# A change to a kernel

A Trainium2 kernel in Tile for eight cores. Each change is traced through the code before it is run; then its result is given, and at the end why.

## The inputs

From the reference program:

~~~python
kernel_name = 'mk_xattn_ffn_d2_seqx_r8_2cc354'
~~~

The reference program's inputs, by name, type and shape, before any split over the cores:

~~~text
x: bfloat16 [2, 512, 128]
ctx_1024: bfloat16 [2, 77, 128]
L0_xattn_Wq: bfloat16 [128, 128]
L0_xattn_bq: bfloat16 [128]
L0_xattn_Wk: bfloat16 [128, 128]
L0_xattn_bk: bfloat16 [128]
L0_xattn_Wv: bfloat16 [128, 128]
L0_xattn_bv: bfloat16 [128]
L0_xattn_scale: bfloat16 [1, 1, 128]
L0_ffn_Wr: bfloat16 [8, 128]
L0_ffn_W1: bfloat16 [8, 512, 128]
L0_ffn_W2: bfloat16 [8, 128, 256]
L1_xattn_Wq: bfloat16 [128, 128]
L1_xattn_Wkv: bfloat16 [128, 256]
L1_ffn_W1: bfloat16 [512, 128]
L1_ffn_b1: bfloat16 [512]
L1_ffn_W2: bfloat16 [128, 512]
L1_ffn_b2: bfloat16 [128]
~~~

## The kernel

This version passes the check below.

~~~python
from concourse import bass, masks, mybir
F32 = mybir.dt.float32
BF = mybir.dt.bfloat16
I16 = mybir.dt.int16
ACT = mybir.ActivationFunctionType
ALU = mybir.AluOpType
AX = mybir.AxisListType
ENG = mybir.EngineType
J = 77
CORES = ("core_a", "core_b", "hbm")
def input_shard_spec():
    return {
        "x": ("core_a", ("core_b", "hbm"), None),
        "ctx_1024": ("core_a", None, None),
        "L0_ffn_W1": (CORES, None, None),
        "L0_ffn_W2": (CORES, None, None),
    }
def kernel(tc, ins, outs):
    nc = tc.nc
    V, S, PE, G_, SP = nc.vector, nc.scalar, nc.tensor, nc.gpsimd, nc.sync
    out = outs[0]
    PSUM = bass.MemoryType.PSUM
    with (
        tc.tile_pool(name="sb", bufs=1) as sb,
        tc.tile_pool(name="ps", bufs=2, space=PSUM) as ps,
        tc.manual_schedule(engines={ENG.PE, ENG.DVE, ENG.Activation, ENG.Pool, ENG.SP}),
    ):
        def T(shape, dt=BF, name=None):
            return sb.tile(list(shape), dt, name=name)
        def P(tag, shape=(128, 512), dt=F32):
            return ps.tile(list(shape), dt, name="p_" + tag, tag=tag)
        def cols(name, k):
            return T([128, k], F32, name=name)
        w1a = T([128, 2, 8, 256], name="w1a")
        w2a = T([128, 2, 8, 128], name="w2a")
        every = T([128, 8, 128], name="every")
        body(tc, nc, ins, out, T, P, cols, w1a, w2a, every)
def body(tc, nc, ins, out, T, P, cols, w1a, w2a, every):
    V, S, PE, G_, SP = nc.vector, nc.scalar, nc.tensor, nc.gpsimd, nc.sync
    sc = T([128, 1], name="sc")
    wz = T([128, 128], name="wz")
    ident = T([128, 128], name="ident")
    V.memset(wz[:], 0.0)
    V.memset(ident[:], 1.0)
    bkc = T([128, 1], name="bkc")
    bvb = T([128, 128], name="bvb")
    G_.dma_start(out=sc[:], in_=ins["L0_xattn_scale"][0].rearrange("a d -> d a"))
    G_.dma_start(out=bkc[:], in_=ins["L0_xattn_bk"][:].unsqueeze(1))
    G_.affine_select(out=ident[:], in_=ident[:], pattern=[[-1, 128]], compare_op=ALU.is_equal, fill=0.0,
                     base=0, channel_multiplier=1)
    G_.dma_start(out=bvb[:J], in_=ins["L0_xattn_bv"][:].unsqueeze(0).to_broadcast([J, 128]))
    with tc.collective(replica_groups=[list(range(8))], shared_outs=[w1a[:], w2a[:], every[:]], sems=3) as cc:
        sem_w1, sem_w2, sem_out = cc.sems
        ctx, x = T([128, 128], name="ctx"), T([128, 128], name="x")
        wk, wq, wv = (T([128, 128], name=n) for n in ("wk", "wq", "wv"))
        bqc = T([128, 1], name="bqc")
        b1r, b2r = T([1, 512], name="b1r"), T([1, 128], name="b2r")
        wr = T([8, 128], name="wr")
        w1 = T([128, 4, 128], name="w1")
        w2 = T([128, 256], name="w2")
        lq, lkv = T([128, 128], name="lq"), T([128, 256], name="lkv")
        f1, f2 = T([128, 4, 128], name="f1"), T([128, 512], name="f2")
        loads = (
            (x[:], ins["x"][0]),
            (ctx[:J], ins["ctx_1024"][0]),
            (wk[:], ins["L0_xattn_Wk"][:]),
            (wq[:], ins["L0_xattn_Wq"][:]),
            (wv[:], ins["L0_xattn_Wv"][:]),
            (bqc[:], ins["L0_xattn_bq"][:].unsqueeze(1)),
            (w1[:], ins["L0_ffn_W1"][0].rearrange("(b p) c -> p b c", b=4)),
            (w2[:], ins["L0_ffn_W2"][0]),
            (lq[:], ins["L1_xattn_Wq"][:]),
            (lkv[:], ins["L1_xattn_Wkv"][:]),
            (f1[:], ins["L1_ffn_W1"][:].rearrange("(p t) c -> p t c", t=4)),
            (f2[:], ins["L1_ffn_W2"][:]),
        )
        for o, i in loads:
            SP.dma_start(out=o, in_=i)
        S.preload_act_table_set("natural_log_exp_and_others")
        identf = T([128, 128], F32, name="identf")
        hm = T([128, 144], F32, name="hm")
        onesr = T([1, 128], name="onesr")
        onesf = T([128, 128], F32, name="onesf")
        onesc = T([128, 1], name="onesc")
        vaug = T([128, 144], name="vaug")
        m192 = cols("m192", 1)
        stats = {n: cols("st" + n, 12) for n in "abcd"}
        nhalf = cols("nhalf", 1)
        x3 = T([128, 129], F32, name="x3")
        V.memset(x3[:, 128:129], (128 * 1e-5) ** 0.5)
        V.memset(identf[:], 1.0)
        V.memset(hm[:], 1.0)
        for n in "abcd":
            V.memset(stats[n][:, 6:12], 0.0)
            V.memset(stats[n][:, 8:9], 128 * 1e-5)
        V.memset(nhalf[:], -0.5)
        V.memset(m192[:], -192.0)
        V.memset(onesr[:], 1.0)
        V.memset(onesc[:], 1.0)
        V.memset(vaug[:J, 128:144], 1.0)
        V.memset(onesf[:], 1.0)
        for ap, pat in ((hm[:, 0:128], [[8, 16], [0, 8]]), (hm[:, 128:144], [[8, 16]])):
            G_.affine_select(out=ap, in_=ap, pattern=[[-s, n] for s, n in pat],
                             compare_op=ALU.is_ge, fill=0.0, base=0, channel_multiplier=1)
            G_.affine_select(out=ap, in_=ap, pattern=pat,
                             compare_op=ALU.is_ge, fill=0.0, base=7, channel_multiplier=-1)
        G_.affine_select(out=identf[:], in_=identf[:], pattern=[[-1, 128]], compare_op=ALU.is_equal, fill=0.0,
                         base=0, channel_multiplier=1)
        cm = T([128, 129], name="cm")
        V.memset(cm[:, 128:129], 1.0 / 128)
        G_.tensor_scalar(out=cm[:, 0:128], in0=identf[:], scalar1=1.0, scalar2=-1.0 / 128, op0=ALU.mult, op1=ALU.add)
        G_.dma_start(out=wr[:], in_=ins["L0_ffn_Wr"][:])
        def moments(xin, name):
            st, ag = stats[name], cols("ag" + name, 2)
            V.bn_stats(out=st[:, 0:6], in_=xin)
            V.bn_aggr(out=ag[:], in_=st[:])
            return ag
        def rstd_act(ag, name):
            rs = cols("rs" + name, 2)
            S.activation(out=rs[:, 0:1], in_=ag[:, 1:2], func=ACT.Ln)
            S.activation(out=rs[:, 1:2], in_=rs[:, 0:1], func=ACT.Exp, scale=-0.5)
            return rs[:, 1:2]
        def rstd_pool(ag, name):
            rs = cols("rs" + name, 1)
            G_.tensor_tensor(out=rs[:], in0=ag[:, 1:2], in1=nhalf[:], op=ALU.pow)
            return rs[:]
        def norm(xin, m, rs, name):
            xn = T([128, 128], name="xn" + name)
            V.tensor_scalar(out=xn[:], in0=xin, scalar1=m, scalar2=rs, op0=ALU.subtract, op1=ALU.mult)
            pt = P("c", (128, 128), BF)
            PE.transpose(pt[:], xn[:], ident[:])
            return pt
        def xT(pt, name):
            xt = T([128, 128], name="xt" + name)
            V.tensor_copy(out=xt[:], in_=pt[:])
            return xt
        pz = P("w", (128, 512))
        def warm(n):
            for _ in range(n):
                PE.matmul(pz[:, 0:128], lhsT=wz[:], rhs=wz[:], start=True, stop=True)
        warm(19)
        stA, agA, rsA = stats["a"], cols("aga", 2), cols("rsA", 2)
        V.bn_stats(out=stA[:, 0:6], in_=x[:])
        V.bn_aggr(out=agA[:], in_=stA[:])
        pc = P("c", (128, J), BF)
        PE.transpose(pc[:], ctx[:J], ident[:J, :J])
        ctxT = T([128, J], name="ctxT")
        V.tensor_copy(out=ctxT[:], in_=pc[:])
        spc = cols("spc", 6)
        S.activation(out=spc[:, 0:1], in_=sc[:], func=ACT.Abs)
        S.activation(out=rsA[:, 0:1], in_=agA[:, 1:2], func=ACT.Ln)
        S.activation(out=spc[:, 1:2], in_=spc[:, 0:1], func=ACT.Exp, scale=-1.0)
        S.activation(out=rsA[:, 1:2], in_=rsA[:, 0:1], func=ACT.Exp, scale=-0.5)
        S.activation(out=spc[:, 2:3], in_=spc[:, 1:2], func=ACT.Ln, bias=1.0)
        bc = cols("bc", 2)
        V.tensor_scalar(out=bc[:, 0:1], in0=bkc[:], scalar1=1e-6, scalar2=None, op0=ALU.add)
        warm(4)
        pk = P("g", (128, J))
        PE.matmul(pk[:], lhsT=wk[:], rhs=ctxT[:], start=True, stop=True)
        k1, k2, k3, k6 = (T([128, J], name=n) for n in ("k1", "k2", "k3", "k6"))
        V.tensor_scalar(out=k1[:], in0=pk[:], scalar1=bc[:, 0:1], scalar2=1e-6, op0=ALU.add, op1=ALU.max)
        V.scalar_tensor_tensor(out=spc[:, 3:4], in0=sc[:], scalar=0.0, in1=spc[:, 2:3], op0=ALU.max, op1=ALU.add)
        V.tensor_tensor(out=k2[:], in0=k1[:], in1=k1[:], op=ALU.mult)
        S.activation(out=spc[:, 4:5], in_=spc[:, 3:4], func=ACT.Ln)
        r26 = T([128, 2], name="r26")
        rq = T([128, 1], name="rq")
        r6 = cols("r6", 1)
        S.activation(out=r26[:, 0:1], in_=spc[:, 4:5], func=ACT.Exp, scale=-2.0)
        S.activation(out=r26[:, 1:2], in_=spc[:, 4:5], func=ACT.Exp, scale=-6.0)
        S.activation(out=r6[:], in_=spc[:, 4:5], func=ACT.Exp, scale=-6.0)
        warm(9)
        ptA = norm(x[:], agA[:, 0:1], rsA[:, 1:2], "a")
        V.tensor_tensor(out=k3[:], in0=k2[:], in1=k1[:], op=ALU.mult)
        V.tensor_tensor(out=k6[:], in0=k3[:], in1=k3[:], op=ALU.mult)
        V.tensor_scalar(out=rq[:], in0=r26[:, 0:1], scalar1=1e12, scalar2=None, op0=ALU.mult)
        w1m, w2m = T([128, 2, 256], name="w1m"), T([128, 2, 128], name="w2m")
        pw1 = P("w", (128, 4, 128), BF)
        warm(2)
        pv = P("v", (128, 128))
        pw = P("g", (128, 128), BF)
        PE.matmul(pv[:J], lhsT=ctxT[:], rhs=wv[:], start=True, stop=True)
        PE.transpose(pw[:J], k3[:], ident[:])
        k3T = T([128, 128], name="k3T")
        pab = P("c", (128, 2))
        PE.matmul(pab[:J, 0:1], lhsT=k2[:], rhs=r26[:, 0:1], start=True, stop=True)
        PE.matmul(pab[:J, 1:2], lhsT=k6[:], rhs=r26[:, 1:2], start=True, stop=True)
        xt = xT(ptA, "a")
        V.tensor_scalar(out=bc[:, 1:2], in0=bqc[:], scalar1=1e-6, scalar2=None, op0=ALU.add)
        V.tensor_tensor(out=vaug[:J, 0:128], in0=pv[:J], in1=bvb[:J], op=ALU.add)
        lnk = cols("lnk", 4)
        S.activation(out=lnk[:J, 0:2], in_=pab[:J], func=ACT.Ln)
        S.copy(out=k3T[:J], in_=pw[:J])
        pq = P("v", (128, 128))
        PE.matmul(pq[:], lhsT=wq[:], rhs=xt[:], start=True, stop=True)
        S.activation(out=lnk[:J, 2:3], in_=lnk[:J, 1:2], func=ACT.Exp, scale=-0.5)
        S.activation(out=lnk[:J, 3:4], in_=lnk[:J, 0:1], func=ACT.Exp, scale=0.5)
        for b in range(4):
            PE.transpose(pw1[:, b, :], w1[:, b, :], ident[:])
        q1, q2, q3, q6 = (T([128, 128], name=n) for n in ("q1", "q2", "q3", "q6"))
        lw = T([128, 128], F32, name="lw")
        V.tensor_scalar(out=q1[:], in0=pq[:], scalar1=bc[:, 1:2], scalar2=1e-6, op0=ALU.add, op1=ALU.max)
        vs = T([128, 144], name="vs")
        V.tensor_scalar(out=vs[:J], in0=vaug[:J], scalar1=lnk[:J, 2:3], scalar2=lnk[:J, 3:4], op0=ALU.mult, op1=ALU.mult)
        pkv = P("g", (128, 144))
        warm(2)
        PE.matmul(pkv[:], lhsT=k3T[:J], rhs=vs[:J], start=True, stop=True)
        S.activation(out=lw[:], in_=q1[:], func=ACT.Ln)
        S.activation(out=q6[:], in_=lw[:], func=ACT.Exp, scale=6.0)
        V.tensor_tensor(out=q2[:], in0=q1[:], in1=q1[:], op=ALU.mult)
        V.tensor_tensor(out=q3[:], in0=q2[:], in1=q1[:], op=ALU.mult)
        S.copy(out=w1m[:].rearrange("c g f -> c (g f)"), in_=pw1[:].rearrange("c b p -> c (b p)"))
        cc.remote_dma_broadcast_einops(w1a[:], w1m[:], remote_sem=sem_w1, repeat="R c g f -> S c g R f")
        kvb = T([128, 144], name="kvb")
        V.scalar_tensor_tensor(out=kvb[:], in0=pkv[:], scalar=r6[:], in1=hm[:], op0=ALU.mult, op1=ALU.mult)
        pw2 = P("g", (128, 2, 128), BF)
        w2v = w2[:].rearrange("c (p h) -> c h p", h=2)
        for h in range(2):
            PE.transpose(pw2[:, h, :], w2v[:, h], ident[:])
        warm(2)
        pabq = P("c", (128, 2))
        PE.matmul(pabq[:, 0:1], lhsT=q2[:], rhs=rq[:], start=True, stop=True)
        PE.matmul(pabq[:, 1:2], lhsT=q6[:], rhs=r26[:, 1:2], start=True, stop=True)
        lnq = cols("lnq", 4)
        S.activation(out=lnq[:, 0:2], in_=pabq[:, 0:2], func=ACT.Ln)
        S.activation(out=lnq[:, 3:4], in_=lnq[:, 0:1], func=ACT.Exp, scale=-0.5)
        S.activation(out=lnq[:, 2:3], in_=lnq[:, 1:2], func=ACT.Exp, scale=0.5)
        S.preload_act_table_set("silu_and_others")
        warm(2)
        pn = P("c", (128, 144))
        PE.matmul(pn[:], lhsT=q3[:], rhs=kvb[:], start=True, stop=True)
        V.tensor_copy(out=w2m[:], in_=pw2[:])
        for h in range(2):
            cc.remote_dma_broadcast_einops(w2a[:, h], w2m[:, h, :], remote_sem=sem_w2,
                                           repeat="R (q t) c -> S (R q) t c", sizes={"q": 16, "t": 8})
        G_.dma_start(out=b1r[:], in_=ins["L1_ffn_b1"][:].unsqueeze(0))
        G_.dma_start(out=b2r[:], in_=ins["L1_ffn_b2"][:].unsqueeze(0))
        pl = P("v", (128, 128))
        PE.matmul(pl[:], lhsT=lq[:], rhs=cm[:, 0:128], start=True, stop=True)
        lqT = T([128, 128], name="lqT")
        pl2 = P("g", (128, J))
        PE.matmul(pl2[:], lhsT=lkv[:, 0:128], rhs=ctxT[:], start=True, stop=True)
        lk = T([128, J], name="lk")
        pwr = P("v", (128, 8), BF)
        PE.transpose(pwr[:], wr[:], ident[:8, :8])
        wrb = T([128, 8], name="wrb")
        warm(8)
        fsrc = (f1[:].rearrange("p t c -> p (t c)"), f2[:])
        fs = cols("fs", 6)
        fa = [T([128, 512], name=f"fa{i}") for i in range(2)]
        qa = [T([128, 512], name=f"qa{i}") for i in range(2)]
        qb = [T([128, 512], name=f"qb{i}") for i in range(2)]
        qt = [T([128, 4, 128], name=f"qt{i}") for i in range(2)]
        pm = P("g", (128, 2))
        def magnitude(i):
            for t in range(4):
                PE.matmul(pm[:, i:i + 1], lhsT=fa[i][:, t * 128:t * 128 + 128], rhs=onesc[:], start=(t == 0), stop=(t == 3))
        def absolute(i):
            V.tensor_scalar(out=fa[i][:].bitcast(I16), in0=fsrc[i].bitcast(I16), scalar1=0x7FFF, scalar2=None,
                            op0=ALU.bitwise_and)
        wrt = cols("wrt", 8)
        den = cols("den", 16)
        V.scalar_tensor_tensor(out=den[:], in0=lnq[:, 2:3].to_broadcast([128, 16]), scalar=lnq[:, 3:4],
                               in1=pn[:, 128:144], op0=ALU.mult, op1=ALU.add)
        V.tensor_copy(out=wrb[:], in_=pwr[:])
        rden = T([128, 16, 1], F32, name="rden")
        V.reciprocal(out=rden[:, :, 0], in_=den[:])
        V.tensor_copy(out=lk[:], in_=pl2[:])
        pwr = P("g", (128, 8))
        PE.matmul(pwr[:], lhsT=cm[:, 0:128], rhs=wrb[:], start=True, stop=True)
        warm(14)
        at = T([128, 16, 8], F32, name="at")
        V.tensor_tensor(out=at[:], in0=pn[:, 0:128].rearrange("p (h d) -> p h d", d=8),
                        in1=rden[:].to_broadcast([128, 16, 8]), op=ALU.mult)
        x1 = T([128, 128], F32, name="x1")
        V.tensor_copy(out=wrt[:], in_=pwr[:])
        V.tensor_tensor(out=x1[:], in0=at[:].rearrange("p h d -> p (h d)"), in1=x[:], op=ALU.add)
        px = P("v", (128, 128))
        PE.transpose(px[:], x1[:], identf[:])
        G = T([128, J], name="G")
        lvT = T([128, J], name="lvT")
        lv1 = T([128, 129], name="lv1")
        agB = moments(x1[:], "b")
        rB = rstd_pool(agB, "b")
        V.tensor_copy(out=lqT[:], in_=pl[:])
        absolute(0)
        absolute(1)
        warm(3)
        def quant(i):
            G_.tensor_scalar(out=qa[i][:], in0=fsrc[i], scalar1=fs[:, 4 + i:5 + i], scalar2=192.0, op0=ALU.mult, op1=ALU.add)
        def clip(i):
            V.tensor_scalar(out=qb[i][:], in0=qa[i][:], scalar1=193.0, scalar2=191.0, op0=ALU.min, op1=ALU.max)
        def flip(i, tag):
            p = P(tag, (128, 4, 128), BF)
            for t in range(4):
                src = qb[i][:, t * 128:(t + 1) * 128] if i == 0 else qb[i][:].rearrange("c (p t) -> c p t", t=4)[:, :, t]
                PE.transpose(p[:, t, :], src, ident[:])
            return p
        x1t = T([128, 128], F32, name="x1t")
        S.copy(out=x1t[:], in_=px[:])
        pv1 = P("v", (128, J))
        PE.matmul(pv1[:], lhsT=lkv[:, 128:256], rhs=ctxT[:], start=True, stop=True)
        plg = P("c", (128, 8))
        PE.matmul(plg[:], lhsT=x1t[:], rhs=wrt[:], start=True, stop=True)
        S.copy(out=lvT[:], in_=pv1[:])
        pG = P("g", (128, J))
        PE.matmul(pG[:], lhsT=lqT[:], rhs=lk[:], start=True, stop=True)
        S.activation(out=G[:], in_=pG[:], func=ACT.Copy, scale=float(128 ** -0.5))
        mx, rt = cols("mx", 8), cols("rt", 4)
        warm(6)
        ptB = norm(x1[:], agB[:, 0:1], rB, "b")
        pv2 = P("v", (128, 129))
        PE.matmul(pv2[:J], lhsT=lvT[:], rhs=cm[:], start=True, stop=True)
        S.copy(out=lv1[:J], in_=pv2[:J])
        warm(2)
        magnitude(0)
        magnitude(1)
        pms = cols("pms", 2)
        V.max(out=mx[:], in_=plg[:])
        V.tensor_scalar(out=rt[:, 0:1], in0=mx[:, 0:1], scalar1=mx[:, 1:2], scalar2=rB, op0=ALU.subtract, op1=ALU.mult)
        xt = xT(ptB, "b")
        S.activation(out=rt[:, 1:2], in_=rt[:, 0:1], func=ACT.Tanh, scale=0.5)
        S.copy(out=pms[:], in_=pm[:])
        ra, rb = T([128, 8, 1], F32, name="ra"), T([128, 8, 1], F32, name="rb")
        V.tensor_scalar(out=ra[:, :, 0], in0=plg[:], scalar1=mx[:, 1:2], scalar2=0.5, op0=ALU.is_ge, op1=ALU.mult)
        V.scalar_tensor_tensor(out=rb[:, :, 0], in0=plg[:], scalar=mx[:, 0:1], in1=ra[:, :, 0], op0=ALU.is_ge, op1=ALU.subtract)
        cc.wait_inc(sem_w1, 16, acquire=[w1a[:]])
        cc.wait_inc(sem_w2, 32, acquire=[w2a[:]])
        def w1blk(g, k, t):
            return w1a[:, g].rearrange("c r (q t) -> c (r q) t", t=16)[:, :, 4 * k + t]
        def gate(k):
            pg = P("g", (128, 4, 128))
            for t in range(4):
                PE.matmul(pg[:, t, :], lhsT=w1blk(1, k, t), rhs=xt[:], start=True, stop=True)
            s = T([128, 4, 128], name=f"silu{k}")
            S.activation(out=s[:], in_=pg[:], func=ACT.Silu)
            return s
        def val(k, tag="v"):
            p = P(tag, (128, 4, 128))
            for t in range(4):
                PE.matmul(p[:, t, :], lhsT=w1blk(0, k, t), rhs=xt[:], start=True, stop=True)
            return p
        po = P("c", (128, 128))
        def down(k, a, a2=None):
            for t in range(4):
                src = a if a2 is None or t < 2 else a2
                PE.matmul(po[:], lhsT=src[:, t, :], rhs=w2a[:, t % 2, 2 * k + t // 2, :], start=(k + t == 0), stop=(k + t == 6))
        def prod(k, s, p):
            a = T([128, 4, 128], name=f"sv{k}")
            V.tensor_tensor(out=a[:], in0=p, in1=s[:], op=ALU.mult)
            return a
        def weigh(k, a, eng=V):
            b = T([128, 4, 128], name=f"act{k}")
            eng.tensor_tensor(out=b[:], in0=a[:], in1=rwb[:].to_broadcast([128, 4, 128]), op=ALU.mult)
            return b
        PE.matmul(pz[:, 0:128], lhsT=w1a[:, 1, 0, 0:128], rhs=wz[:], start=True, stop=True)
        pg0 = P("g", (128, 4, 128))
        s0 = T([128, 4, 128], name="silu0")
        a0 = T([128, 4, 128], name="sv0")
        p0 = P("v", (128, 4, 128))
        for t in range(4):
            PE.matmul(pg0[:, t, :], lhsT=w1blk(1, 0, t), rhs=xt[:], start=True, stop=True)
        for t in range(4):
            PE.matmul(p0[:, t, :], lhsT=w1blk(0, 0, t), rhs=xt[:], start=True, stop=True)
        for h in range(2):
            S.activation(out=s0[:, 2 * h:2 * h + 2], in_=pg0[:, 2 * h:2 * h + 2], func=ACT.Silu)
        rw = T([128, 8, 16], BF, name="rw")
        V.scalar_tensor_tensor(out=rw[:], in0=rb[:].to_broadcast([128, 8, 16]), scalar=rt[:, 1:2],
                               in1=ra[:].to_broadcast([128, 8, 16]), op0=ALU.mult, op1=ALU.add)
        prw = P("c", (128, 128))
        rwb = T([128, 1, 128], BF, name="rwb")
        s1 = gate(1)
        p1 = val(1)
        PE.matmul(prw[:], lhsT=rw[:].rearrange("p e q -> p (e q)"), rhs=ident[:], start=True, stop=True)
        V.tensor_tensor(out=a0[:, 0:2], in0=p0[:, 0:2], in1=s0[:, 0:2], op=ALU.mult)
        V.tensor_tensor(out=a0[:, 2:4], in0=p0[:, 2:4], in1=s0[:, 2:4], op=ALU.mult)
        S.copy(out=rwb[:, 0, :], in_=prw[:])
        s2 = gate(2)
        p2 = val(2, "w")
        a1 = prod(1, s1, p1[:])
        b0 = weigh(0, a0, G_)
        s3 = gate(3)
        p3 = val(3)
        v3 = T([128, 4, 128], name="v3")
        S.copy(out=v3[:], in_=p3[:])
        pm2 = P("c", (128, 2))
        PE.matmul(pm2[:], lhsT=onesf[:], rhs=pms[:], start=True, stop=True)
        b1 = T([128, 4, 128], name="act1")
        b1w = T([128, 4, 128], name="act1v")
        def weigh1(lo, hi, eng, o):
            eng.tensor_tensor(out=o[:, lo:hi], in0=a1[:, lo:hi], in1=rwb[:].to_broadcast([128, hi - lo, 128]), op=ALU.mult)
        weigh1(0, 2, G_, b1)
        a2 = prod(2, s2, p2[:])
        weigh1(2, 3, V, b1w)
        b2 = weigh(2, a2)
        S.preload_act_table_set("natural_log_exp_and_others")
        a3 = prod(3, s3, v3[:])
        weigh1(3, 4, V, b1w)
        b3 = weigh(3, a3)
        V.tensor_scalar(out=fs[:, 2:4], in0=pm2[:], scalar1=1.0 / 65536, scalar2=1e-8, op0=ALU.mult, op1=ALU.max)
        V.reciprocal(out=fs[:, 4:6], in_=fs[:, 2:4])
        quant(0)
        quant(1)
        warm(4)
        down(0, b0)
        warm(2)
        down(2, b2)
        down(1, b1, b1w)
        down(3, b3)
        warm(6)
        x2b = T([128, 128], name="x2b")
        x2 = T([128, 128], F32, name="x2")
        V.tensor_tensor(out=x2b[:], in0=po[:], in1=x1[:], op=ALU.add)
        agC = moments(x2b[:], "c")
        V.scalar_tensor_tensor(out=x2[:], in0=po[:], scalar=agC[:, 0:1], in1=x1[:], op0=ALU.subtract, op1=ALU.add)
        pt = P("c", (128, 128), BF)
        PE.transpose(pt[:], x2b[:], ident[:])
        warm(5)
        x2T = T([128, 128], name="x2T")
        S.copy(out=x2T[:], in_=pt[:])
        rC = rstd_act(agC, "c")
        pS = P("c", (128, J))
        PE.matmul(pS[:], lhsT=x2T[:], rhs=G[:], start=True, stop=True)
        sm = cols("sm", 4)
        V.tensor_reduce(out=sm[:, 0:1], in_=pS[:], axis=AX.X, op=ALU.max, negate=True)
        V.tensor_tensor(out=sm[:, 3:4], in0=sm[:, 0:1], in1=rC, op=ALU.mult)
        clip(0)
        warm(8)
        fl0 = flip(0, "g")
        pr = T([128, J], name="pr")
        S.activation(out=pr[:], in_=pS[:], func=ACT.Exp, bias=sm[:, 3:4], scale=rC, accum_out=sm[:, 1:2])
        S.preload_act_table_set("gelu_and_others")
        clip(1)
        def shift(i, p):
            V.tensor_scalar(out=qt[i][:], in0=p[:], scalar1=192.0, scalar2=None, op0=ALU.subtract)
        pT = P("c", (128, 128), BF)
        PE.transpose(pT[:J], pr[:], ident[:])
        prT = T([128, 128], name="prT")
        V.tensor_copy(out=prT[:J], in_=pT[:J])
        V.reciprocal(out=sm[:, 2:3], in_=sm[:, 1:2])
        shift(0, fl0)
        pO = P("c", (128, 129))
        PE.matmul(pO[:], lhsT=prT[:J], rhs=lv1[:J], start=True, stop=True)
        pF = P("v", (128, 128))
        PE.matmul(pF[:], lhsT=onesr[:], rhs=b2r[:], start=True, stop=False)
        b1v = b1r[:].rearrange("a (p t) -> a p t", t=4)
        ph = [P("g", (128, 2, 128)) for _ in range(2)]
        for t in range(4):
            PE.matmul(ph[t // 2][:, t % 2, :], lhsT=b1v[:, :, t], rhs=onesr[:], start=(t % 2 == 0), stop=False)
        fl1 = flip(1, "w")
        warm(12)
        V.scalar_tensor_tensor(out=x3[:, 0:128], in0=pO[:, 0:128], scalar=sm[:, 2:3], in1=x2[:], op0=ALU.mult, op1=ALU.add)
        sq = T([128, 129], F32, name="sq")
        ssD, rsD, m3 = cols("ssD", 1), cols("rsD", 1), cols("m3", 1)
        V.scalar_tensor_tensor(out=sq[:], in0=x3[:], scalar=1.0, in1=x3[:], op0=ALU.mult, op1=ALU.mult, accum_out=ssD[:])
        G_.tensor_tensor(out=rsD[:], in0=ssD[:], in1=nhalf[:], op=ALU.pow)
        V.scalar_tensor_tensor(out=m3[:], in0=pO[:, 128:129], scalar=sm[:, 2:3], in1=agC[:, 0:1], op0=ALU.mult, op1=ALU.add)
        shift(1, fl1)
        xnD = T([128, 128], name="xnD")
        V.tensor_scalar(out=xnD[:], in0=x3[:, 0:128], scalar1=rsD[:], scalar2=float(128 ** 0.5), op0=ALU.mult, op1=ALU.mult)
        ptD = P("c", (128, 128), BF)
        PE.transpose(ptD[:], xnD[:], ident[:])
        warm(4)
        xt = xT(ptD, "d")
        hs = []
        for k in range(2):
            for t in (2 * k, 2 * k + 1):
                PE.matmul(ph[k][:, t % 2, :], lhsT=qt[0][:, t, :], rhs=xt[:], start=False, stop=(t % 2 == 1))
            h = T([128, 2, 128], name=f"h{k}")
            S.activation(out=h[:], in_=ph[k][:], func=ACT.Gelu)
            hs.append(h)
        for k in range(2):
            for t in range(2):
                PE.matmul(pF[:], lhsT=hs[k][:, t, :], rhs=qt[1][:, 2 * k + t, :], start=False, stop=(k + t == 2))
        mine = T([128, 128], name="mine")
        V.scalar_tensor_tensor(out=mine[:], in0=pF[:], scalar=m3[:], in1=x3[:, 0:128], op0=ALU.add, op1=ALU.add)
        cc.remote_dma_broadcast_einops(every[:], mine[:], remote_sem=sem_out, repeat="R (a b) f -> S (R a) b f", sizes={"a": 16, "b": 8})
        cc.wait_inc(sem_out, 16, acquire=[every[:]])
    SP.dma_start(out=out[:, :, :].flatten_outer_dims().rearrange("(p b) d -> p b d", b=8), in_=every[:])
~~~

## The check

Each version is built for the chip and then run in the instruction-level simulator with its race detector on. The run must end, and the outputs must be finite and agree with the reference within bounds. A version can fail by a data race, a semaphore race, a deadlock, NaN or inf, wrong values, a read of memory that it has not written, or a refusal by the build. The simulator fills memory that was never written with NaN and refuses most reads of bytes that still belong to an earlier tile. Tile gives a tile its slot at its first write; tiles of one tag take their slots in the order in which the code first writes them, while other ready work may be reordered; a deadlock over slots is found when the kernel is built.

## Change 1, to the kernel above

~~~diff
--- before.py
+++ after.py
@@ -33,7 +33,7 @@
             return T([128, k], F32, name=name)
         w1a = T([128, 2, 8, 256], name="w1a")
         w2a = T([128, 2, 8, 128], name="w2a")
-        every = T([128, 8, 128], name="every")
+        every = [T([128, 4, 128], name=f"every{h}") for h in range(2)]
         body(tc, nc, ins, out, T, P, cols, w1a, w2a, every)
 def body(tc, nc, ins, out, T, P, cols, w1a, w2a, every):
     V, S, PE, G_, SP = nc.vector, nc.scalar, nc.tensor, nc.gpsimd, nc.sync
@@ -49,8 +49,8 @@
     G_.affine_select(out=ident[:], in_=ident[:], pattern=[[-1, 128]], compare_op=ALU.is_equal, fill=0.0,
                      base=0, channel_multiplier=1)
     G_.dma_start(out=bvb[:J], in_=ins["L0_xattn_bv"][:].unsqueeze(0).to_broadcast([J, 128]))
-    with tc.collective(replica_groups=[list(range(8))], shared_outs=[w1a[:], w2a[:], every[:]], sems=3) as cc:
-        sem_w1, sem_w2, sem_out = cc.sems
+    with tc.collective(replica_groups=[list(range(8))], shared_outs=[w1a[:], w2a[:], every[0][:], every[1][:]], sems=4) as cc:
+        sem_w1, sem_w2, *sem_out = cc.sems
         ctx, x = T([128, 128], name="ctx"), T([128, 128], name="x")
         wk, wq, wv = (T([128, 128], name=n) for n in ("wk", "wq", "wv"))
         bqc = T([128, 1], name="bqc")
@@ -99,6 +99,9 @@
         V.memset(onesc[:], 1.0)
         V.memset(vaug[:J, 128:144], 1.0)
         V.memset(onesf[:], 1.0)
+        hs = [T([128, 4, 128], name=f"h{h}") for h in range(2)]
+        for h in range(2):
+            V.memset(hs[h][:, :, 64 - 64 * h:128 - 64 * h], 0.0)
         for ap, pat in ((hm[:, 0:128], [[8, 16], [0, 8]]), (hm[:, 128:144], [[8, 16]])):
             G_.affine_select(out=ap, in_=ap, pattern=[[-s, n] for s, n in pat],
                              compare_op=ALU.is_ge, fill=0.0, base=0, channel_multiplier=1)
@@ -440,12 +443,14 @@
         shift(0, fl0)
         pO = P("c", (128, 129))
         PE.matmul(pO[:], lhsT=prT[:J], rhs=lv1[:J], start=True, stop=True)
-        pF = P("v", (128, 128))
-        PE.matmul(pF[:], lhsT=onesr[:], rhs=b2r[:], start=True, stop=False)
+        pF = [P("v", (128, 128)) for _ in range(2)]
+        for h in range(2):
+            PE.matmul(pF[h][:], lhsT=onesr[:], rhs=b2r[:], start=True, stop=False)
         b1v = b1r[:].rearrange("a (p t) -> a p t", t=4)
-        ph = [P("g", (128, 2, 128)) for _ in range(2)]
-        for t in range(4):
-            PE.matmul(ph[t // 2][:, t % 2, :], lhsT=b1v[:, :, t], rhs=onesr[:], start=(t % 2 == 0), stop=False)
+        ph = [P("g", (128, 4, 64)) for _ in range(2)]
+        for h in range(2):
+            for t in range(4):
+                PE.matmul(ph[h][:, t, :], lhsT=b1v[:, :, t], rhs=onesr[:, 0:64], start=(t == 0), stop=False)
         fl1 = flip(1, "w")
         warm(12)
         V.scalar_tensor_tensor(out=x3[:, 0:128], in0=pO[:, 0:128], scalar=sm[:, 2:3], in1=x2[:], op0=ALU.mult, op1=ALU.add)
@@ -461,18 +466,23 @@
         PE.transpose(ptD[:], xnD[:], ident[:])
         warm(4)
         xt = xT(ptD, "d")
-        hs = []
-        for k in range(2):
-            for t in (2 * k, 2 * k + 1):
-                PE.matmul(ph[k][:, t % 2, :], lhsT=qt[0][:, t, :], rhs=xt[:], start=False, stop=(t % 2 == 1))
-            h = T([128, 2, 128], name=f"h{k}")
-            S.activation(out=h[:], in_=ph[k][:], func=ACT.Gelu)
-            hs.append(h)
-        for k in range(2):
-            for t in range(2):
-                PE.matmul(pF[:], lhsT=hs[k][:, t, :], rhs=qt[1][:, 2 * k + t, :], start=False, stop=(k + t == 2))
-        mine = T([128, 128], name="mine")
-        V.scalar_tensor_tensor(out=mine[:], in0=pF[:], scalar=m3[:], in1=x3[:, 0:128], op0=ALU.add, op1=ALU.add)
-        cc.remote_dma_broadcast_einops(every[:], mine[:], remote_sem=sem_out, repeat="R (a b) f -> S (R a) b f", sizes={"a": 16, "b": 8})
-        cc.wait_inc(sem_out, 16, acquire=[every[:]])
-    SP.dma_start(out=out[:, :, :].flatten_outer_dims().rearrange("(p b) d -> p b d", b=8), in_=every[:])
+        x3m = T([128, 128], F32, name="x3m")
+        V.tensor_scalar(out=x3m[:], in0=x3[:, 0:128], scalar1=m3[:], scalar2=None, op0=ALU.add)
+        mine = [T([128, 128], name=f"mine{h}") for h in range(2)]
+        for h in range(2):
+            r = slice(64 * h, 64 * h + 64)
+            for t in range(4):
+                PE.matmul(ph[h][:, t, :], lhsT=qt[0][:, t, :], rhs=xt[:, r], start=False, stop=(t == 3))
+            S.activation(out=hs[h][:, :, r], in_=ph[h][:], func=ACT.Gelu)
+        for h in range(2):
+            r = slice(64 * h, 64 * h + 64)
+            for t in range(4):
+                PE.matmul(pF[h][:], lhsT=hs[h][:, t, :], rhs=qt[1][:, t, :], start=False, stop=(t == 3))
+            V.tensor_tensor(out=mine[h][r], in0=pF[h][r], in1=x3m[r], op=ALU.add)
+            cc.remote_dma_broadcast_einops(every[h][:], mine[h][r], remote_sem=sem_out[h],
+                                           repeat="R (a b) f -> S (R a) b f", sizes={"a": 16, "b": 4})
+        for h in range(2):
+            cc.wait_inc(sem_out[h], 16, acquire=[every[h][:]])
+    ov = out[:, :, :].flatten_outer_dims().rearrange("(r h a b) d -> h r a (b d)", r=8, h=2, b=4)
+    for h in range(2):
+        SP.dma_start(out=ov[h], in_=every[h][:].rearrange("p b f -> p (b f)"))
~~~

### Trace

1. Hunks in order.
   - `every` becomes two tiles [128, 4, 128] bf16, `every0` and `every1`.
   - `tc.collective` lists both as shared outs and takes `sems=4`; `sem_out` becomes a list.
   - New early tiles `h0`, `h1` [128, 4, 128], each with half its columns memset on VectorE.
   - `pF` becomes two tiles of tag "v". `ph` keeps two tiles of tag "g", now [128, 4, 64], each seeded by four bias matmuls.
   - The tail is split by row half: new `x3m`, two `mine` tiles, two broadcasts, two waits and two output DMAs through `ov`.

2. Names and semaphores. `sem_w1, sem_w2, *sem_out = cc.sems` with four entries leaves `sem_out` as a list of two. `every` reaches `body` as a list, and every later use indexes it: `every[0][:]`, `every[h][:]`. No line still uses `every[:]`. The names `h0` and `h1` were previously created in the removed loop, so they are not duplicated.

3. Is every byte of `hs` written before the matmuls read it? For h=0 the memset slice is 64-0 : 128-0, columns 64..127; GELU writes r = 0..63. For h=1 the memset slice is 0..63; GELU writes 64..127. Together these cover 128 columns in each of four t planes. `lhsT=hs[h][:, t, :]` reads all 128. The two writers touch disjoint columns, and both precede the read in the traced code, so Tile derives both dependencies. No NaN enters there.

4. PSUM slots of tag "v", two buffers. The last first-writes are `p0`, `p1`, `p3`, then `pF[0]`, `pF[1]`. `pF[0]` needs the slot of `p1`, whose last reader is `a1 = prod(1, s1, p1[:])`; `pF[1]` needs the slot of `p3`, whose last reader is `S.copy(out=v3[:], in_=p3[:])`. Both readers stand well before and depend on nothing later. The second `pF` tile introduces no cycle.

5. PSUM slots of tag "g". The order is the gate tile of k=3, `fl0`, `ph[0]`, `ph[1]`. `ph[0]` follows the gate tile, read by `s3`. `ph[1]` follows `fl0`, whose reader `shift(0, fl0)` is on VectorE before the seeds. On VectorE, what precedes it needs `pr`, `pT` and `clip`, and none of those waits for a seed. Each `ph` tile is 4*64*4 = 1024 bytes, within one 2 KiB bank.

6. Does a start flag destroy a partial sum? The Trainium skill's PSUM page states that the first flagged matmul clears the written bits of the whole bank over its quadrants, and that an unflagged one overwrites clear bits and adds to set bits. For `ph[0]`: t=0 has start=True and writes columns 0..63; t=1..3 have start=False and overwrite columns 64..255 with the bias, setting bits. The second pass (start=False, t=0..3) adds `qt[0].T @ xt[:, r]` to each 64-column block. `ph[1]` has its own bank. `pF[0]` and `pF[1]` each receive one flagged seed of 128 columns in separate banks, then four adding matmuls. No clear falls within an open sum.

7. Shapes. Seed: lhsT [1,128], rhs `onesr[:, 0:64]` [1,64], output [128,64]. First layer: rhs `xt[:, r]` [128,64], output [128,64]. GELU: input [128,4,64], output `hs[h][:, :, r]` [128,4,64]. Second layer: output [128,128] with hidden block t against `qt[1][:, t, :]`. The old code used hidden index 2k+t, which also runs 0..3, so the contraction is unchanged. Rows outside r become zero plus bias and are not read.

8. Bank conflicts. While ScalarE reads `ph[0]`, TensorE writes `ph[1]` in another slot. While VectorE reads `pF[0][r]`, TensorE writes `pF[1]` in another slot. Within each tile the reader waits for the last write. No shared bank is touched concurrently without order.

9. VectorE tail. `x3m` = x3 + m3, with `m3` [128,1] fp32 written earlier. `tensor_tensor` takes one PSUM input `pF[h][r]` and one SBUF input `x3m[r]`, output `mine[h][r]`; for h=1 all start at partition 64. Only one tensor operand comes from PSUM, as required. The sum pF + m3 + x3 is kept. `mine[h]` is read only over r, the written half.

10. Broadcast. The source has 64 rows = a*b = 16*4; the destination has (R a) = 8*16 = 128 partitions, b = 4, f = 128: exactly `every[h]`. On receive counts, `sem_w1` waits 16 after one broadcast and `sem_w2` 32 after two, so 16 per broadcast. Each `sem_out[h]` carries one broadcast and waits 16. Could one half's increments satisfy the other's wait? No, because the semaphores differ. Both sends are issued before either wait, so no core withholds its second half behind a receive.

11. Output mapping. `ov` splits 1024 rows as r=8, h=2, a=16, b=4: row = 128r + 64h + 4a + b. `every[h]` partition 16r + a, slot b, holds local row 64h + 4a + b of rank r. First: r=0, h=0, a=0, b=0 is row 0. Middle: r=3, h=1, a=5, b=2 is 384+64+20+2 = 470, from partition 53. Last: 7,1,15,3 gives 896+64+60+3 = 1023. Values land correctly.

12. Is the store itself legal? `ov[h]` has shape [8,16,512], with strides 16384, 512, 1; the source is [128,512]. The element counts agree at 65536, and the traversal order agrees. r and a cannot merge, since 16*512 = 8192 differs from 16384. The DMA page of the Trainium skill derives the engine count from each side's own slowest dimension, and reports DMAs whose two sides split dims differently, though DRAM to DRAM and on another chip. Here the count is at most 8 engines, slower only. Whether the builder insists on equal shapes is not shown by any printed line, so this stays a residual risk.

13. Are the stores ordered after arrival? Each `wait_inc` has `acquire=[every[h][:]]`, and both precede the stores, so each read of `every[h]` depends on its acquire.

14. Weighing. No definite fault was met: coverage, banks, counts and row mapping all close. The riskiest new access is the store through `ov[h]`, closed for ordering by `cc.wait_inc(sem_out[h], 16, acquire=[every[h][:]])` and for values by the row arithmetic, with its unequal shapes the remaining doubt. The forecast is that it passes, with a build refusal as the main alternative.

Verdict before the run: it passes the check (chance of passing: 74 in 100).

### Result

The version passed the check.

## Why change 1 passed

A near version read memory that it had not written, or went out of bounds:

~~~text
concourse.bass_interp.WorkerFailure: Worker process crashed during simulation: 1 (exit code 1), 2 (exit code 1), 3 (exit code 1), 4 (exit code 1), 5 (exit code 1), 6 (exit code 1), 7 (exit code 1), 8 (exit code 1)
Worker 1 raised ValueError: every0_104: access pattern [[8192, 8], [1, 8192]] at element offset 0, with 2-byte elements, spans bytes [0, 16384) of each partition, counted from the tensor's first byte there, but the tensor's bytes there are [0, 1024). On trn2 a run past the end does not wrap into the next partition: it lands on whatever is allocated after the tensor in the same one. Keep the access inside the tensor, or allocate one tensor that covers the whole range
[cut]
~~~

From that version to this one:

~~~diff
--- before.py
+++ after.py
@@ -486,3 +486,3 @@
     ov = out[:, :, :].flatten_outer_dims().rearrange("(r h a b) d -> h r a (b d)", r=8, h=2, b=4)
     for h in range(2):
-        SP.dma_start(out=ov[h], in_=every[h][:].rearrange("(r a) b f -> r a (b f)", r=8))
+        SP.dma_start(out=ov[h], in_=every[h][:].rearrange("p b f -> p (b f)"))
~~~

The output stores could most easily have broken. `every[h]` is [128, 4, 128] bf16, so each partition holds 4 x 128 x 2 = 1024 bytes.

The near version differs in one line: its SBUF side was `"(r a) b f -> r a (b f)", r=8`. That leaves 8 entries in dim 0 and moves the 16 values of `a` to a later dim. `a` steps 512 elements, one whole row, so it merges with the 512-element run: 16 x 512 = 8192, the message's `[[8192, 8], [1, 8192]]`. Only dim 0 selects partitions; the rest runs along one partition, 8192 x 2 = 16384 bytes against 1024, and the read was refused.

The rule stands in the message and in the Trainium skill's DMA page, which says later steps are applied inside the partition's row.

The passing line `"p b f -> p (b f)"` keeps all 128 partitions in dim 0 and 512 contiguous elements, exactly 1024 bytes. The r/a split stays only on the DRAM side, in `ov`, where it is legal.

The order also holds: each sender adds 2 to every receiver's semaphore, so eight senders give 16, and the stores read buffers named in `acquire=`. No chip run is shown.

The trace in hindsight. Steps 11 and 12 decided the case: row 470 does come from partition 53, and 8 x 16 x 512 equals 128 x 512, 65536 elements. Step 12 settled on the right access but left the partition rule unsaid. The row arithmetic that step 14 names as closing the values would hold for the near version's view as well; what separates the two is `p` staying alone in dim 0. The open doubt in step 12, whether unequal shapes are accepted, was a guess about the builder, and the pass settles it for this build and simulator.

To carry over. When a change splits a DMA's DRAM side into more dims than its SBUF tile has, check that the SBUF view still takes all its partitions from dim 0 and that the later dims stay within one partition's bytes.
